# A change to a kernel

A Trainium2 kernel in Tile for eight cores. Each change is traced through the code before it is run; then its result is given, and at the end why.

## The inputs

From the reference program:

~~~python
kernel_name = 'mk_sandwich_d1_jaxref_r4_a0256f'
_drawn_inputs = setup_float32
def setup_float32(seed: int=0):
    np.random.seed(seed)
    _w = jnp.asarray
    def _L0_attn_setup():
        import jax, jax.numpy as jnp
        import numpy as np
        B, T, HID = (16, 128, 256)
        NH, NKV, D = (8, 4, 128)
        THETA = 10000.0
        def _rotate_half(x):
            x1, x2 = (x[..., :x.shape[-1] // 2], x[..., x.shape[-1] // 2:])
            return jnp.concatenate((-x2, x1), axis=-1)
        key = jax.random.key(0)
        k0, k1, k2, k3, k4 = jax.random.split(key, 5)
        s = 0.02
        return {'hidden_states': jax.random.normal(k0, (B, T, HID), dtype=jnp.float32), 'Wq': s * jax.random.normal(k1, (HID, NH * D), dtype=jnp.float32), 'Wk': s * jax.random.normal(k2, (HID, NKV * D), dtype=jnp.float32), 'Wv': s * jax.random.normal(k3, (HID, NKV * D), dtype=jnp.float32), 'Wo': s * jax.random.normal(k4, (NH * D, HID), dtype=jnp.float32)}
    _L0_attn_in = _L0_attn_setup()
    def _L0_ffn_setup():
        import jax, jax.numpy as jnp
        import numpy as np
        N_EXPERTS = 8
        TOP_K = 2
        D_MODEL = 256
        HIDDEN = 1024
        ROUTED_H = 256
        BATCH, SEQ = (2, 1024)
        key = jax.random.key(0)
        ks = jax.random.split(key, 8)
        std = 0.02
        return {'x': jax.random.normal(ks[0], (BATCH, SEQ, D_MODEL), dtype=jnp.float32), 'w12': std * jax.random.normal(ks[1], (N_EXPERTS, 2 * ROUTED_H, D_MODEL), dtype=jnp.float32), 'w3': std * jax.random.normal(ks[2], (N_EXPERTS, D_MODEL, ROUTED_H), dtype=jnp.float32), 'shared_w1': std * jax.random.normal(ks[3], (HIDDEN, D_MODEL), dtype=jnp.float32), 'shared_w2': std * jax.random.normal(ks[4], (HIDDEN, D_MODEL), dtype=jnp.float32), 'shared_w3': std * jax.random.normal(ks[5], (D_MODEL, HIDDEN), dtype=jnp.float32), 'router_w': std * jax.random.normal(ks[6], (N_EXPERTS, D_MODEL), dtype=jnp.float32), 'expert_bias': jnp.zeros((N_EXPERTS,), dtype=jnp.float32)}
    _L0_ffn_in = _L0_ffn_setup()
    _d = {'L0_attn_hidden_states': _L0_attn_in['hidden_states'], 'L0_attn_Wq': _L0_attn_in['Wq'], 'L0_attn_Wk': _L0_attn_in['Wk'], 'L0_attn_Wv': _L0_attn_in['Wv'], 'L0_attn_Wo': _L0_attn_in['Wo'], 'L0_ffn_w12': _L0_ffn_in['w12'], 'L0_ffn_w3': _L0_ffn_in['w3'], 'L0_ffn_shared_w1': _L0_ffn_in['shared_w1'], 'L0_ffn_shared_w2': _L0_ffn_in['shared_w2'], 'L0_ffn_shared_w3': _L0_ffn_in['shared_w3'], 'L0_ffn_router_w': _L0_ffn_in['router_w'], 'L0_ffn_expert_bias': _L0_ffn_in['expert_bias']}
    _x0 = _d['L0_attn_hidden_states']
    _d['L0_attn_hidden_states'] = jax.random.normal(jax.random.fold_in(jax.random.key(0), 1), (16, 512, 256), dtype=_x0.dtype)
    del _x0
    return _d
def setup_float32(seed=0):
    import zlib
    import numpy as np
    out = dict(_drawn_inputs(seed))
    spreads = {'L0_ffn_expert_bias': (0.0, 0.1)}
    factors = {}
    for name, (base, spread) in spreads.items():
        noise = np.random.default_rng([zlib.crc32(name.encode()), seed]).standard_normal(out[name].shape)
        drawn = base * np.exp(spread * noise) if base else spread * noise
        out[name] = jnp.asarray(drawn.astype(out[name].dtype))
    for name, factor in factors.items():
        out[name] = (out[name] * factor).astype(out[name].dtype)
    return out
def setup_inputs():
    return {k: jnp.asarray(v).astype(jnp.bfloat16) for k, v in setup_float32(0).items()}
~~~

## The kernel

This version passes the check below. Parts that the changes do not touch are left out, as marked.

~~~python
from contextlib import ExitStack
import numpy as np
import ml_dtypes
import concourse.bass as bass
from concourse import mybir
from concourse.libnrt import PhysicalAddress, logical_to_physical_core_id
from concourse.replica_groups import get_dma_mask_from_physical
BF = mybir.dt.bfloat16
F = mybir.dt.float32
I32 = mybir.dt.int32
U32 = mybir.dt.uint32
ALU = mybir.AluOpType
ACT = mybir.ActivationFunctionType
ET = mybir.EngineType
AX = mybir.AxisListType
EPS = 1e-5
NH, NKV, T, HID, E = 8, 4, 512, 256, 8
SCALE = 1.0 / float(np.sqrt(128.0))
NT = 15
BAD_AT = 8191.5
def input_shard_spec():
    return {"L0_attn_hidden_states": (("core_a", "core_b", "hbm"), None, None)}
def bf16(a):
    return np.ascontiguousarray(a).astype(ml_dtypes.bfloat16)
def rope_tables():
    d = np.arange(64, dtype=np.float64) * 2.0 / 128.0
    inv = 1.0 / 10000.0**d
    ang = np.outer(inv, np.arange(T, dtype=np.float64))
    cos, sin = np.cos(ang), np.sin(ang)
    return np.stack([bf16(np.concatenate([cos, cos], 0)), bf16(np.concatenate([-sin, sin], 0))], 1)
def small_consts():
    return np.concatenate([bf16(np.eye(128)), bf16(np.triu(np.ones((128, 128)), 1)), bf16(np.ones((128, 128)))], 1)
def route_consts():
    row = np.concatenate([np.arange(8.0), np.arange(4) * 128.0, np.tril(np.ones((8, 8)), -1).ravel(), np.arange(15.0), [0.0]])
    return np.tile(row.astype(np.float32), (128, 1))
def kernel(tc, ins, outs):
# ... lines 37 to 42 left out
    XS = [nc.dram_tensor(f"xslots{b}", [NT * 128, 256], BF) for b in range(2)]
    YS = [nc.dram_tensor(f"yslots{b}", [NT * 128, 256], BF) for b in range(2)]
    es = ExitStack()
    with es:
        W = es.enter_context(tc.sbuf_pool(name="w", bufs=1))
        A = es.enter_context(tc.sbuf_pool(name="act", bufs=1))
        P = es.enter_context(tc.psum_pool(name="ps", bufs=1))
        att = ExitStack()
        Q = att.enter_context(tc.sbuf_pool(name="att", bufs=2))
        M = es.enter_context(tc.sbuf_pool(name="tmp", bufs=2, side="right"))
        def big(dt=F, n=1024):
            return P.tile([128, n], dt, name="big", tag="big", bufs=2)
        def sm(dt=F, n=512):
            return P.tile([128, n], dt, name="sm", tag="sm", bufs=4)
        es.enter_context(tc.manual_schedule(engines={ET.SP, ET.PE, ET.Pool, ET.DVE, ET.Activation}))
        xs = A.tile([128, 8, 256], BF, name="xs")
        xv = x.rearrange("(n p) d -> p n d", p=128)
        cst = W.tile([128, 384], BF, name="cst")
        wq = Q.tile([128, 2, 1024], BF, name="wq", bufs=1)
        wk = Q.tile([128, 2, 512], BF, name="wk", bufs=1)
        wv = Q.tile([128, 2, 512], BF, name="wv", bufs=1)
        cs = Q.tile([128, 2, T], BF, name="cs", bufs=1)
        wo = W.tile([128, 8, 256], BF, name="wo")
        rw = W.tile([8, 256], BF, name="rw")
        rc = W.tile([128, 92], F, name="rc")
        biasb = W.tile([128, 8], BF, name="biasb")
# ... lines 69 to 80 left out
        w1T = W.tile([128, 2, 1024], BF, name="w1T")
        w2T = W.tile([128, 2, 1024], BF, name="w2T")
        w3T = W.tile([128, 8, 256], BF, name="w3T")
        rT = W.tile([128, 2, 16], BF, name="rT")
        weT = W.tile([128, 8, 1536], BF, name="weT")
        neghalf = W.tile([128, 8], F, name="neghalf")
        epst = W.tile([128, 8], F, name="epst")
        zero = W.tile([128, 256], BF, name="zero")
        warm = W.tile([128, 1], F, name="warm")
# ... lines 90 to 92 left out
        nc.scalar.activation(out=warm[:], in_=epst[:, 0:1], func=ACT.Sqrt)
        pw = sm()
        for _ in range(18):
            nc.tensor.matmul(pw[:, 0:256], lhsT=zero[:, 0:128], rhs=zero[:], start=True, stop=True)
        vsb = Q.tile([128, 8, 4, 130], BF, name="vsb", bufs=1)
        nc.gpsimd.memset(vsb[:, :, :, 128:129], 1.0)
        def load_early():
            nc.sync.dma_start(out=wo[:], in_=ins["L0_attn_Wo"][:, :].rearrange("(k p) n -> p k n", p=128))
            nc.sync.dma_start_transpose(out=w1T[:], in_=ins["L0_ffn_shared_w1"][:, :])
            nc.sync.dma_start_transpose(out=w2T[:], in_=ins["L0_ffn_shared_w2"][:, :])
        def load_late():
            nc.sync.dma_start(out=rc[:], in_=rc_d[:, :])
            nc.sync.dma_start(out=biasb[:], in_=ins["L0_ffn_expert_bias"][:].rearrange("(o e) -> o e", o=1).broadcast_to([128, 8]))
            for b in range(2):
                nc.sync.dma_start(out=XS[b][:, :].rearrange("(n p) d -> p n d", p=128), in_=zero[:, None, :].broadcast_to([128, NT, 256]))
            nc.sync.dma_start_transpose(out=w3T[:], in_=ins["L0_ffn_shared_w3"][:, :])
            for e in range(8):
                nc.sync.dma_start_transpose(out=weT[:, e, 0:1024].rearrange("p (k h) -> p k h", k=2), in_=ins["L0_ffn_w12"][e, :, :])
                nc.sync.dma_start_transpose(out=weT[:, e, 1024:1536].rearrange("p (k h) -> p k h", k=2), in_=ins["L0_ffn_w3"][e, :, :])
        def rstd_into(r, var_ap, n):
            ve = M.tile([128, n], F, name="ve", tag=f"ve{n}", bufs=4)
            nc.gpsimd.tensor_tensor(out=ve[:], in0=var_ap, in1=epst[:, 0:n], op=ALU.add)
            nc.gpsimd.tensor_tensor(out=r[:], in0=ve[:], in1=neghalf[:, 0:n], op=ALU.pow)
        def rstd_of(var_ap, n, tag):
            r = A.tile([128, n], F, name="rs" + tag)
            rstd_into(r, var_ap, n)
            return r
        def stats_later(src, mv_out):
            st = M.tile([128, 6], F, name="st", bufs=6)
            nc.vector.bn_stats(out=st[:], in_=src)
            yield
            nc.vector.bn_aggr(out=mv_out, in_=st[:])
        def stats(src, mv_out):
            for _ in stats_later(src, mv_out):
                pass
        xT = Q.tile([128, 2, 1024], BF, name="xT", bufs=1)
        qk = Q.tile([128, 8, 3, T], BF, name="qk", bufs=1)
        def ln_in(b):
            mv = A.tile([128, 4, 2], F, name=f"mv1_{b}")
            xh = Q.tile([128, 4, 256], BF, name="xh")
            rs = M.tile([128, 4], F, name="rs1")
            for n in range(4):
                stats(xs[:, 4 * b + n, :], mv[:, n, :])
            nc.scalar.activation(out=rs[:], in_=mv[:, :, 1], func=ACT.Sqrt, bias=epst[:, 0:1])
            nc.vector.reciprocal(out=rs[:], in_=rs[:])
            for n in range(4):
                nc.vector.tensor_scalar(out=xh[:, n, :], in0=xs[:, 4 * b + n, :], scalar1=mv[:, n, 0:1], scalar2=rs[:, n : n + 1], op0=ALU.subtract, op1=ALU.mult)
            return xh
        def ln_turn(b, xh, hh):
            pt = sm(BF, 1024)
            for n in (2 * hh, 2 * hh + 1):
                for k in range(2):
                    o = k * 256 + (n - 2 * hh) * 128
                    nc.tensor.transpose(pt[:, o : o + 128], xh[:, n, k * 128 : (k + 1) * 128], ident)
            c0 = b * 512 + hh * 256
            nc.scalar.copy(out=xT[:, :, c0 : c0 + 256], in_=pt[:, 0:512].rearrange("p (k t) -> p k t", k=2))
        turning = []
        def turn_step():
            if turning:
                turning.pop(0)()
        def qk_chunk(b, c, pool_t2):
            p = big()
            for i in range(2):
                h = 2 * c + i
# ... lines 157 to 160 left out
            raw = Q.tile([128, 2, T], BF, name="raw", bufs=4)
            swp = Q.tile([128, 2, T], BF, name="swp", bufs=11)
            nc.scalar.copy(out=raw[:], in_=p[:].rearrange("p (i t) -> p i t", i=2))
            nc.sync.dma_start(out=swp[0:64], in_=raw[64:128])
            nc.sync.dma_start(out=swp[64:128], in_=raw[0:64])
# ... lines 166 to 168 left out
            def second():
                eng = nc.gpsimd if pool_t2 else nc.vector
                eng.tensor_tensor(out=swp[:], in0=swp[:], in1=sb, op=ALU.mult)
            def both():
                nc.vector.tensor_tensor(out=dst, in0=dst, in1=swp[:], op=ALU.add)
# ... lines 174 to 176 left out
            else:
                turning.append(lambda: (second(), both()))
        def v_tile(b, n):
            p = sm()
            for k in range(2):
                nc.tensor.matmul(p[:], lhsT=xT[:, k, (4 * b + n) * 128 : (4 * b + n + 1) * 128], rhs=wv[:, k, :], start=(k == 0), stop=(k == 1))
            nc.scalar.copy(out=vsb[:, 4 * b : 4 * b + 4, n, 0:128], in_=p[:].rearrange("p (g d) -> p g d", g=4))
        def qkv(b):
            for ci, c in enumerate([4, 0, 1, 5, 2, 3]):
                qk_chunk(b, c, ci in ((1, 3, 5), (1, 3))[b])
                yield
                if ci in (1, 2):
                    for n in (2 * ci - 2, 2 * ci - 1):
                        v_tile(b, n)
                        yield
        osb = A.tile([128, 8, 4, 2, 128], BF, name="osb")
        rl = A.tile([128, 2, 32], F, name="rl")
        rlv = rl[:].rearrange("p b (i h) -> p b i h", i=4)
        PARTS = ([(0, 512)], [(1, 384)], [(2, 256), (3, 128)])
        def attn(b):
            def score(g, widths, ptiles):
                p = big()
                tot = sum(w for _, w in widths)
                pt = Q.tile([128, 2, tot], BF, name=f"pt{widths[0][0]}", bufs=3)
                for i in range(2):
                    off = 0
                    for j, w in widths:
                        nc.tensor.matmul(p[:, i * 512 + off : i * 512 + off + w], lhsT=qk[:, 4 * b + g, 2, j * 128 : (j + 1) * 128], rhs=qk[:, 4 * b + g, i, j * 128 : 512], start=True, stop=True)
                        off += w
                nc.scalar.activation(out=pt[:], in_=p[:].rearrange("p (i t) -> p i t", i=2)[:, :, 0:tot], func=ACT.Exp, scale=SCALE)
                off = 0
                for j, w in widths:
                    nc.gpsimd.affine_select(out=pt[:, :, off : off + 128], in_=pt[:, :, off : off + 128], pattern=[[0, 2], [1, 128]], compare_op=ALU.is_ge, fill=0.0, base=0, channel_multiplier=-1)
                    ptiles.append((pt, off))
                    off += w
            def weighted(g, i, ptiles):
                po = sm()
                for h in range(2):
                    for j in range(i + 1):
                        pt, off = ptiles[j]
                        s = off + (i - j) * 128
                        nc.tensor.matmul(po[:, h * 129 : (h + 1) * 129], lhsT=pt[:, h, s : s + 128], rhs=vsb[:, 4 * b + g, j, 0:129], start=(j == 0), stop=(j == i))
                pov = po[:, 0:258].rearrange("p (h d) -> p h d", h=2)
                r2 = rlv[:, b, i, 2 * g : 2 * g + 2]
                nc.vector.reciprocal(out=r2, in_=pov[:, :, 128])
                yield
                nc.vector.tensor_tensor(out=osb[:, 4 * b + g, i, :, :], in0=pov[:, :, 0:128], in1=r2[:, :, None].broadcast_to([128, 2, 128]), op=ALU.mult)
            prev = []
            for w in PARTS:
                score(0, w, prev)
                yield []
            for g in range(4):
                cur = []
                for w, rows in zip(PARTS, ((0, 1), (2,), (3,))):
                    if g < 3:
                        score(g + 1, w, cur)
                    yield [weighted(g, i, prev) for i in rows]
                prev = cur
        def range_flag():
            ok = A.tile([128, 64], F, name="ok")
            okb = A.tile([128, 64], BF, name="okb")
            flat = rl[:].rearrange("p b n -> p (b n)")
            nc.vector.tensor_scalar(out=ok[:], in0=flat, scalar1=1e-20, scalar2=None, op0=ALU.is_ge)
            nc.vector.scalar_tensor_tensor(out=okb[:], in0=flat, scalar=1e30, in1=ok[:], op0=ALU.is_le, op1=ALU.mult)
            yield
            pf = sm()
            nc.tensor.matmul(pf[0:1, 0:64], lhsT=ones[:, 0:1], rhs=okb[:], start=True, stop=True)
            cnt = A.tile([1, 1], F, name="okc")
            nc.vector.tensor_reduce(out=cnt[:], in_=pf[0:1, 0:64], axis=AX.X, op=ALU.add)
            bad = flag["bad"] = A.tile([1, 1], I32, name="bad")
            nc.vector.tensor_scalar(out=bad[:], in0=cnt[:], scalar1=BAD_AT, scalar2=None, op0=ALU.is_lt)
            yield
        flag = {}
        def one(ap):
            return ap.rearrange("p o d -> p (o d)")
        def one2(ap):
            return ap.rearrange("p o q d -> p (o q d)")
        def attn_true_max():
            with tc.For_i(0, 8) as bg:
                with tc.For_i(0, 2) as r:
                    for i in range(4):
                        n = (i + 1) * 128
                        p = sm()
                        nc.tensor.matmul(p[:, 0:n], lhsT=one2(qk[:, bass.ds(bg, 1), bass.ds(r, 1), i * 128 : n]), rhs=one(qk[:, bass.ds(bg, 1), 2, 0:n]), start=True, stop=True)
                        s = Q.tile([128, 512], F, name="fs", tag="swp", bufs=11)
                        nc.scalar.copy(out=s[:, 0:n], in_=p[:, 0:n])
                        nc.gpsimd.affine_select(out=s[:, i * 128 : n], in_=s[:, i * 128 : n], pattern=[[-1, 128]], compare_op=ALU.is_ge, fill=-3.0e38, base=0, channel_multiplier=1)
                        m = M.tile([128, 1], F, name="fm")
                        nc.vector.tensor_reduce(out=m[:], in_=s[:, 0:n], axis=AX.X, op=ALU.max)
                        nc.vector.tensor_scalar(out=s[:, 0:n], in0=s[:, 0:n], scalar1=m[:], scalar2=None, op0=ALU.subtract)
                        pe = Q.tile([128, 1024], BF, name="fp", tag="raw", bufs=4)
                        nc.scalar.activation(out=pe[:, 0:n], in_=s[:, 0:n], func=ACT.Exp, scale=SCALE)
                        tp = sm(BF, 1024)
                        for j in range(i + 1):
                            nc.tensor.transpose(tp[:, j * 128 : (j + 1) * 128], pe[:, j * 128 : (j + 1) * 128], ident)
                        ts = Q.tile([128, 1024], BF, name="ft", tag="raw", bufs=4)
                        nc.vector.tensor_copy(out=ts[:, 0:n], in_=tp[:, 0:n])
                        po = sm()
                        for j in range(i + 1):
                            nc.tensor.matmul(po[:, 0:129], lhsT=ts[:, j * 128 : (j + 1) * 128], rhs=one(vsb[:, bass.ds(bg, 1), j, 0:129]), start=(j == 0), stop=(j == i))
                        rr = M.tile([128, 1], F, name="fr")
                        nc.vector.reciprocal(out=rr[:], in_=po[:, 128:129])
                        nc.vector.tensor_scalar(out=one2(osb[:, bass.ds(bg, 1), i, bass.ds(r, 1), :]), in0=po[:, 0:128], scalar1=rr[:], scalar2=None, op0=ALU.mult)
        def post_again():
            with tc.For_i(0, 4) as i:
                pt = sm(BF, 1024)
                for h in range(8):
                    nc.tensor.transpose(pt[:, h * 128 : (h + 1) * 128], one(osb[:, h // 2, bass.ds(i, 1), h % 2, :]), ident)
                oT = Q.tile([128, 8, 128], BF, name="fo", tag="swp", bufs=11)
                nc.scalar.copy(out=oT[:], in_=pt[:].rearrange("p (h t) -> p h t", h=8))
                pa = sm()
                for h in range(8):
                    nc.tensor.matmul(pa[:, 0:256], lhsT=oT[:, h, :], rhs=wo[:, h, :], start=(h == 0), stop=(h == 7))
                ma, mb = M.tile([128, 2], F, name="fma"), M.tile([128, 2], F, name="fmb")
                ra, rb = M.tile([128, 1], F, name="fra"), M.tile([128, 1], F, name="frb")
                xa = M.tile([128, 256], F, name="fxa", bufs=1)
                stats(pa[:, 0:256], ma[:])
                rstd_into(ra, ma[:, 1:2], 1)
                nc.vector.scalar_tensor_tensor(out=xa[:], in0=pa[:, 0:256], scalar=ra[:], in1=one(xs[:, bass.ds(i, 1), :]), op0=ALU.mult, op1=ALU.add)
                stats(xa[:], mb[:])
                rstd_into(rb, mb[:, 1:2], 1)
                nc.vector.tensor_copy(out=one(x1[:, bass.ds(i, 1), :]), in_=xa[:])
                nc.vector.scalar_tensor_tensor(out=nca[:, bass.ds(i, 1)], in0=ma[:, 0:1], scalar=-1.0, in1=ra[:], op0=ALU.mult, op1=ALU.mult)
                xb = M.tile([128, 256], BF, name="fxb", bufs=1)
                nc.vector.tensor_scalar(out=xb[:], in0=xa[:], scalar1=mb[:, 0:1], scalar2=rb[:], op0=ALU.subtract, op1=ALU.mult)
                nc.vector.tensor_copy(out=one(xh2[:, bass.ds(i, 1), :]), in_=xb[:])
                pf = sm(BF, 1024)
                for k in range(2):
                    nc.tensor.transpose(pf[:, k * 128 : (k + 1) * 128], xb[:, k * 128 : (k + 1) * 128], ident)
                for k in range(2):
                    nc.scalar.copy(out=x2T[:, k, bass.ds(i * 128, 128)], in_=pf[:, k * 128 : (k + 1) * 128])
        def shared_h_again(b, units):
            hs = hs_of[b]
            with tc.For_i(0, units) as j:
                p = big()
                for half in range(2):
                    for k in range(2):
                        nc.tensor.matmul(p[:, half * 512 : (half + 1) * 512], lhsT=(w1T, w2T)[half][:, k, bass.ds(j * 128, 128)], rhs=x2T[:, k, b * 512 : (b + 1) * 512], start=(k == 0), stop=(k == 1))
                s = M.tile([128, 512], BF, name="silu", bufs=3)
                nc.scalar.activation(out=s[:], in_=p[:, 0:512], func=ACT.Silu)
                nc.vector.tensor_tensor(out=one(hs[:, bass.ds(j, 1), :]), in0=s[:], in1=p[:, 512:1024], op=ALU.mult)
        x1 = A.tile([128, 8, 256], F, name="x1")
        nca = A.tile([128, 8], F, name="nca")
        xh2 = A.tile([128, 8, 256], BF, name="xh2")
        x2T = A.tile([128, 2, 1024], BF, name="x2T")
        turns = {}
        def post(b, order):
            mva = A.tile([128, 4, 2], F, name=f"mva{b}")
            mvb = A.tile([128, 4, 2], F, name=f"mvb{b}")
            oTs, pas, rsa = {}, {}, {}
            def turn(i):
                pt = sm(BF, 1024)
                for h in range(8):
                    nc.tensor.transpose(pt[:, h * 128 : (h + 1) * 128], osb[:, 4 * b + h // 2, i, h % 2, :], ident)
                if i not in oTs:
                    oTs[i] = M.tile([128, 8, 128], BF, name="oT", bufs=4)
                nc.scalar.copy(out=oTs[i][:], in_=pt[:].rearrange("p (h t) -> p h t", h=8))
                yield
            turns[b] = turn
            rsb = {}
            def project(i):
                n = 4 * b + i
                pa = pas[i] = sm()
                for h in range(8):
                    nc.tensor.matmul(pa[:, 0:256], lhsT=oTs[i][:, h, :], rhs=wo[:, h, :], start=(h == 0), stop=(h == 7))
                yield from stats_later(pa[:, 0:256], mva[:, i, :])
                if "P" not in order:
                    rsa[i] = rstd_of(mva[:, i, 1:2], 1, f"a{n}")
            def residual(i):
                n = 4 * b + i
                nc.vector.scalar_tensor_tensor(out=x1[:, n, :], in0=pas[i][:, 0:256], scalar=rsa[i][:], in1=xs[:, n, :], op0=ALU.mult, op1=ALU.add)
                nc.vector.scalar_tensor_tensor(out=nca[:, n : n + 1], in0=mva[:, i, 0:1], scalar=-1.0, in1=rsa[i][:], op0=ALU.mult, op1=ALU.mult)
                yield
                yield from stats_later(x1[:, n, :], mvb[:, i, :])
                if "P" not in order:
                    rsb[i] = rstd_of(mvb[:, i, 1:2], 1, f"b{n}")
            def both(mv, rs, tag, j):
                r = rstd_of(mv[:, 2 * j : 2 * j + 2, 1], 2, f"{tag}{b}{j}")
                for q in range(2):
                    rs[2 * j + q] = r[:, q : q + 1]
                yield
            def normal(i):
                n = 4 * b + i
                nc.vector.tensor_scalar(out=xh2[:, n, :], in0=x1[:, n, :], scalar1=mvb[:, i, 0:1], scalar2=rsb[i][:], op0=ALU.subtract, op1=ALU.mult)
                yield
            def flip(i):
                n = 4 * b + i
                pt = sm(BF, 1024)
                for k in range(2):
                    nc.tensor.transpose(pt[:, k * 128 : (k + 1) * 128], xh2[:, n, k * 128 : (k + 1) * 128], ident)
                nc.scalar.copy(out=x2T[:, :, n * 128 : (n + 1) * 128], in_=pt[:, 0:256].rearrange("p (k t) -> p k t", k=2))
                yield
            fs = {"T": turn, "A": project, "B": residual, "C": normal, "F": flip, "P": lambda j: both(mva, rsa, "p", j), "Q": lambda j: both(mvb, rsb, "q", j)}
            for slot in order.split():
                yield [fs[slot[0]](int(slot[1]))]
        gate = A.tile([128, 8, 2], F, name="gate")
        idx = A.tile([128, 8, 2], I32, name="idx")
        eis = {}
        keep = {}
        def kept(name, b, shape, dt, pool=A):
            if (name, b) not in keep:
                keep[name, b] = pool.tile(shape, dt, name=f"{name}{b}", bufs=1)
            return keep[name, b]
        def route(b):
            pr = sm()
            for i in range(4):
                for k in range(2):
                    nc.tensor.matmul(pr[:, i * 8 : (i + 1) * 8], lhsT=x2T[:, k, (4 * b + i) * 128 : (4 * b + i + 1) * 128], rhs=rT[:, k, 0:8], start=(k == 0), stop=(k == 1))
            sc = kept("sc", b, [128, 4, 8], F)
            nc.scalar.activation(out=sc[:], in_=pr[:, 0:32].rearrange("p (i e) -> p i e", i=4), func=ACT.Tanh, scale=0.5)
            yield
            nc.vector.tensor_scalar(out=sc[:], in0=sc[:], scalar1=0.5, scalar2=0.5, op0=ALU.mult, op1=ALU.add)
            sel = M.tile([128, 4, 8], F, name="sel")
            nc.vector.tensor_tensor(out=sel[:], in0=sc[:], in1=biasb[:, None, :].broadcast_to([128, 4, 8]), op=ALU.add)
            m8 = M.tile([128, 4, 8], F, name="m8")
            mi = M.tile([128, 4, 8], U32, name="mi")
            for i in range(4):
                nc.vector.max(out=m8[:, i, :], in_=sel[:, i, :])
            for i in range(4):
                nc.vector.max_index(out=mi[:, i, :], in_max=m8[:, i, :], in_values=sel[:, i, :])
            yield
            mf = M.tile([128, 4, 2], F, name="mf")
            nc.vector.tensor_copy(out=mf[:], in_=mi[:, :, 0:2])
            oh = kept("oh", b, [128, 4, 2, 8], F)
            nc.vector.tensor_tensor(out=oh[:], in0=mf[:, :, :, None].broadcast_to([128, 4, 2, 8]), in1=rc[:, None, None, 0:8].broadcast_to([128, 4, 2, 8]), op=ALU.is_equal)
            ohs = kept("ohs", b, [128, 4, 8], BF)
            nc.vector.tensor_tensor(out=ohs[:], in0=oh[:, :, 0, :], in1=oh[:, :, 1, :], op=ALU.add)
            yield
            pc = sm()
            for i in range(4):
                nc.tensor.matmul(pc[:, 32:40], lhsT=ones, rhs=ohs[:, i, :], start=(i == 0), stop=(i == 3))
            for i in range(4):
                nc.tensor.matmul(pc[:, i * 8 : i * 8 + 8], lhsT=upper, rhs=ohs[:, i, :], start=True, stop=(i == 0))
                for q in range(i):
                    nc.tensor.matmul(pc[:, i * 8 : i * 8 + 8], lhsT=ones, rhs=ohs[:, q, :], start=False, stop=(q == i - 1))
            gt = M.tile([128, 8, 4], F, name="gt")
            nc.vector.tensor_tensor(out=gt[:], in0=pc[:, 32:40, None].broadcast_to([128, 8, 4]), in1=rc[:, None, 8:12].broadcast_to([128, 8, 4]), op=ALU.is_gt)
            nt = kept("nt", b, [128, 8], F)
            nc.vector.tensor_reduce(out=nt[:], in_=gt[:], axis=AX.X, op=ALU.add)
            yield
            cm = M.tile([128, 8, 8], F, name="cm")
            nc.vector.tensor_tensor(out=cm[:], in0=nt[:, None, :].broadcast_to([128, 8, 8]), in1=rc[:, 12:76].rearrange("p (a b) -> p a b", a=8), op=ALU.mult)
            first = kept("first", b, [128, 8], F)
            nc.vector.tensor_reduce(out=first[:], in_=cm[:], axis=AX.X, op=ALU.add)
            pm = kept("pm", b, [128, 4, 8], F)
            nc.vector.scalar_tensor_tensor(out=pm[:], in0=first[:, None, :].broadcast_to([128, 4, 8]), scalar=128.0, in1=pc[:, 0:32].rearrange("p (i e) -> p i e", i=4), op0=ALU.mult, op1=ALU.add)
            yield
            pp = M.tile([128, 4, 2, 8], F, name="pp")
            nc.vector.tensor_tensor(out=pp[:], in0=oh[:], in1=pm[:, :, None, :].broadcast_to([128, 4, 2, 8]), op=ALU.mult)
            pf = M.tile([128, 4, 2], F, name="pf")
            nc.vector.tensor_reduce(out=pf[:], in_=pp[:], axis=AX.X, op=ALU.add)
            nc.vector.tensor_copy(out=idx[:, 4 * b : 4 * b + 4, :], in_=pf[:])
            yield
        def route_ids(b):
            nt, first, oh, sc = (keep[name, b] for name in ("nt", "first", "oh", "sc"))
            last = M.tile([1, 8], F, name="last")
            nc.vector.tensor_tensor(out=last[:], in0=first[0:1, :], in1=nt[0:1, :], op=ALU.add)
            le = M.tile([1, 15, 8], F, name="le")
            nc.vector.tensor_tensor(out=le[:], in0=rc[0:1, 76:91, None].broadcast_to([1, 15, 8]), in1=last[:, None, :].broadcast_to([1, 15, 8]), op=ALU.is_ge)
            ef = M.tile([1, 16], F, name="ef")
            nc.vector.tensor_reduce(out=ef[:, 0:15], in_=le[:], axis=AX.X, op=ALU.add)
            ei = A.tile([1, 16], I32, name=f"ei{b}")
            nc.vector.tensor_scalar(out=ei[:, 0:15], in0=ef[:, 0:15], scalar1=7.0, scalar2=None, op0=ALU.min)
            eis[b] = ei
            yield
            tg = M.tile([128, 4, 2, 8], F, name="tg")
            nc.vector.tensor_tensor(out=tg[:], in0=oh[:], in1=sc[:, :, None, :].broadcast_to([128, 4, 2, 8]), op=ALU.mult)
            nc.vector.tensor_reduce(out=gate[:, 4 * b : 4 * b + 4, :], in_=tg[:], axis=AX.X, op=ALU.add)
            yield
        def route_scatter(b):
            sc_ins = []
            for i in range(4):
                for k in range(2):
                    n = 4 * b + i
                    d = nc.gpsimd.indirect_dma_start(out=XS[b][:, :], out_offset=bass.IndirectOffsetOnAxis(ap=idx[:, n, k : k + 1], axis=0), in_=xh2[:, n, :], in_offset=None)
                    for q in sc_ins:
                        tc.declare_no_dep(d.ins, q, reason="every (token, choice) has a slot of its own")
                    sc_ins.append(d.ins)
                    yield
        osend = A.tile([128, 8, 256], BF, name="osend")
        hs_of = {}
        late = []
        def flush():
            while late:
                late.pop(0)()
        def shared_h(b):
            ts = slice(b * 512, (b + 1) * 512)
            hs = hs_of[b] = kept("hs", b, [128, 8, 512], BF, C if b else A)
            def unit(j):
                if b and j % 3 == 2:
                    p = [sm(), sm()]
                else:
                    pb = big()
                    p = [pb[:, 0:512], pb[:, 512:1024]]
                for half in range(2):
                    for k in range(2):
                        wsrc = (w1T if half == 0 else w2T)[:, k, j * 128 : (j + 1) * 128]
                        nc.tensor.matmul(p[half][:, 0:512], lhsT=wsrc, rhs=x2T[:, k, ts], start=(k == 0), stop=(k == 1))
                s = M.tile([128, 512], BF, name="silu", bufs=3)
                nc.scalar.activation(out=s[:], in_=p[0][:, 0:512], func=ACT.Silu)
                flush()
                late.append(lambda: nc.vector.tensor_tensor(out=hs[:, j, :], in0=s[:], in1=p[1][:, 0:512], op=ALU.mult))
            for j in range(8):
                unit(j)
                yield
        def shared_y(b, i, js=range(8), stop=False, py=None):
            py = py or sm()
            for j in js:
                nc.tensor.matmul(py[:, 0:256], lhsT=hs_of[b][:, j, i * 128 : (i + 1) * 128], rhs=w3T[:, j, :], start=(j == 0), stop=stop and j == 7)
            return py
        def sparse_load(b, between=lambda a, z: None):
            xg = []
            for a, z in ((0, 4), (4, 8), (8, 12), (12, 15)):
                xg.append(C.tile([128, 2, (z - a) * 128], BF, name=f"xg{a}", bufs=1))
                nc.sync.dma_start_transpose(out=xg[-1][:], in_=XS[b][a * 128 : z * 128, :])
                between(a, z)
            return xg
        def expert_load(b, tiles):
            for a in range(tiles[0], tiles[-1] + 1, 4):
                z = min(a + 4, tiles[-1] + 1)
                _, vals = nc.values_load_multi_w_load_instructions(eis[b][0:1, a:z], engines=[ET.SP], min_val=0, max_val=7, skip_runtime_bounds_check_because="a count of experts clamped to 7")
                for t in range(a, z):
                    we[b, t] = C.tile([128, 1024], BF, name=f"we{t}", bufs=1)
                    nc.sync.dma_start(out=we[b, t][:], in_=weT[:, bass.ds(vals[t - a], 1), 0:1024].rearrange("p o m -> p (o m)"))
        we = {}
        def sparse(b, xg):
            pairs = [(t, min(2, NT - t)) for t in range(0, NT, 2)]
            hps, ev = {}, {}
            def load_ids(u):
                if u < len(pairs):
                    t0, w = pairs[u]
                    _, vals = nc.values_load_multi_w_load_instructions(eis[b][0:1, t0 : t0 + w], engines=[ET.PE], min_val=0, max_val=7, skip_runtime_bounds_check_because="a count of experts clamped to 7")
                    ev.update({t0 + q: v for q, v in enumerate(vals)})
            def up(u):
                t0, w = pairs[u]
                p = big()
                for q in range(w):
                    t = t0 + q
# ... lines 515 to 519 left out
                s = M.tile([128, 2, 256], BF, name="silu", bufs=3)
                nc.scalar.activation(out=s[:, 0:w, :], in_=pv[:, 0:w, 0:256], func=ACT.Silu)
                hps[u] = C.tile([128, 2, 256], BF, name="hp", bufs=4)
                nc.vector.tensor_tensor(out=hps[u][:, 0:w, :], in0=s[:, 0:w, :], in1=pv[:, 0:w, 256:512], op=ALU.mult)
            def down(u):
                t0, w = pairs[u]
                py = sm()
                for q in range(w):
                    for k in range(2):
                        nc.tensor.matmul(py[:, q * 256 : (q + 1) * 256], lhsT=hps[u][:, q, k * 128 : (k + 1) * 128], rhs=weT[:, bass.ds(ev[t0 + q], 1), 1024 + k * 256 : 1024 + (k + 1) * 256].rearrange("p o m -> p (o m)"), start=(k == 0), stop=(k == 1))
                ys = C.tile([128, 2, 256], BF, name="ys", bufs=3)
                nc.scalar.copy(out=ys[:, 0:w, :], in_=py[:, 0 : 256 * w].rearrange("p (q d) -> p q d", d=256))
                (nc.sync if b and u >= 6 else nc.scalar).dma_start(out=YS[b][t0 * 128 : (t0 + w) * 128, :].rearrange("(q p) d -> p q d", p=128), in_=ys[:, 0:w, :])
            load_ids(0)
            load_ids(1)
            yield
            for u in range(len(pairs) + 2):
                load_ids(u + 2)
                if u < len(pairs):
                    up(u)
                if u >= 2:
                    down(u - 2)
                yield
        def gather(b, i):
            yg = C.tile([128, 2, 256], BF, name="yg", bufs=4)
            for k in range(2):
                n = 4 * b + i
                nc.gpsimd.indirect_dma_start(out=yg[:, k, :], out_offset=None, in_=YS[b][:, :], in_offset=bass.IndirectOffsetOnAxis(ap=idx[:, n, k : k + 1], axis=0))
            return yg
        mvy = A.tile([128, 8, 2], F, name="mvy")
        rsy = {}
        def gate_diag(n):
            dg = C.tile([128, 2, 128], BF, name="dg", bufs=8)
            for k in range(2):
                nc.vector.tensor_scalar(out=dg[:, k, :], in0=ident, scalar1=gate[:, n, k : k + 1], scalar2=None, op0=ALU.mult)
            return dg
        def add_routed(n, py, dg, yg, tail, held=None):
            if held is not None:
                nc.tensor.matmul(py[:, 0:256], lhsT=ident, rhs=held, start=True, stop=False)
            for k in range(2):
                nc.tensor.matmul(py[:, 0:256], lhsT=dg[:, k, :], rhs=yg[:, k, :], start=False, stop=(k == 1))
            stats(py[:, 0:256], mvy[:, n, :])
            if tail:
                rsy[n] = A.tile([128, 1], F, name=f"rsy{n}")
                nc.scalar.activation(out=rsy[n][:], in_=mvy[:, n, 1:2], func=ACT.Sqrt, bias=epst[:, 0:1])
            else:
                rsy[n] = rstd_of(mvy[:, n, 1:2], 1, f"y{n}")
        def finish(n, py, tail=False):
            if tail:
                z = C.tile([128, 256], F, name="z")
                nc.vector.reciprocal(out=rsy[n][:], in_=rsy[n][:])
                nc.vector.tensor_scalar(out=z[:], in0=py[:, 0:256], scalar1=mvy[:, n, 0:1], scalar2=rsy[n][:], op0=ALU.subtract, op1=ALU.mult)
                nc.vector.tensor_tensor(out=osend[:, n, :], in0=z[:], in1=x1[:, n, :], op=ALU.add)
                return
            acc = C.tile([128, 256], F, name="acc")
            cb = M.tile([128, 1], F, name="cb")
            nc.vector.scalar_tensor_tensor(out=acc[:], in0=py[:, 0:256], scalar=rsy[n][:], in1=x1[:, n, :], op0=ALU.mult, op1=ALU.add)
            nc.vector.scalar_tensor_tensor(out=cb[:], in0=mvy[:, n, 0:1], scalar=rsy[n][:], in1=nca[:, n : n + 1], op0=ALU.mult, op1=ALU.subtract, reverse1=True)
            nc.scalar.activation(out=osend[:, n, :], in_=acc[:], func=ACT.Identity, bias=cb[:])
        def together(gens):
            gens = list(gens)
            while gens:
                for g in list(gens):
                    if next(gens[gens.index(g)], gens) is gens:
                        gens.remove(g)
        def group(gen, count=1):
            return [g for _ in range(count) for g in next(gen, None) or ()]
        def step(gen, count=1):
            for _ in range(count):
                together(next(gen, None) or ())
        def drain(gen):
            for gens in gen:
                together(gens or ())
        def own_store(a, z):
            nc.sync.dma_start(out=out[a * 128 : z * 128, :].rearrange("(n p) d -> p n d", p=128), in_=osend[:, a:z, :])
        xh_0 = ln_in(0)
        ln_turn(0, xh_0, 0)
        ln_turn(0, xh_0, 1)
        xh_1 = ln_in(1)
        nc.scalar.activation(out=warm[:], in_=epst[:, 0:1], func=ACT.Exp)
        q0, q1 = qkv(0), qkv(1)
        step(q0, 2)
        ln_turn(1, xh_1, 0)
        step(q0, 2)
        ln_turn(1, xh_1, 1)
        step(q0, 2)
        for _ in range(4):
            turn_step()
            step(q0)
        for _ in range(10):
            turn_step()
            step(q1)
        load_early()
        a0 = attn(0)
        for t in range(15):
            turn_step()
            step(a0)
        while turning:
            turn_step()
        load_late()
        prt = sm(BF, 1024)
        for k in range(2):
            nc.tensor.transpose(prt[:, k * 16 : k * 16 + 8], rw[:, k * 128 : (k + 1) * 128], ident[0:8, 0:8])
        nc.vector.tensor_copy(out=rT[:, :, 0:8], in_=prt[:, 0:32].rearrange("p (k e) -> p k e", k=2)[:, :, 0:8])
        a1, p0, r0 = attn(1), post(0, "T0 T1 A0 T2 A1 B0 T3 A2 B1 C0 A3 B2 C1 F0 B3 C2 F1 C3 F2 F3"), route(0)
        for t in range(15):
            front = group(p0, 2)
            together(front + group(a1))
            if t == 14:
                step(r0)
        drain(a1)
        h0, f, p1 = shared_h(0), range_flag(), post(1, "T0 T1 T2 T3 A0 A1 P0 A2 B0 B1 A3 Q0 P1 C0 C1 B2 B3 F0 F1 Q1 C2 C3 F2 F3")
        step(f)
        step(r0)
        step(h0)
        step(f)
        step(r0)
        step(p1, 2)
        step(r0)
        step(h0)
        step(r0, 2)
        step(h0)
        flush()
        rv = nc.values_load(flag["bad"][0:1, 0:1], min_val=0, max_val=1, skip_runtime_bounds_check_because="a comparison result")
        with tc.If(rv > 0):
            attn_true_max()
            post_again()
            shared_h_again(0, 3)
            together([turns[1](0), turns[1](1)])
            again = route(0)
            step(again, 6)
        att.close()
        C = es.enter_context(tc.sbuf_pool(name="moe", bufs=2))
        nc.scalar.activation(out=warm[:], in_=epst[:, 0:1], func=ACT.Silu)
        r1 = route(1)
        r0i, r0s = route_ids(0), route_scatter(0)
        step(r0i)
        expert_load(0, range(NT))
        ysh = C.tile([128, 4, 256], BF, name="ysh", bufs=1)
        pys = {}
        def early_y():
            for js in (range(5), range(5, 6)):
                for i in range(2):
                    pys[i] = shared_y(0, i, js, py=pys.get(i))
                    yield
        def held_y(i):
            py = shared_y(0, i, *((range(6, 8), True, pys[i]) if i < 2 else (range(8), True)))
            nc.scalar.copy(out=ysh[:, i, :], in_=py[:, 0:256])
        L = {"y": early_y(), "r": r1, "p": p1, "s": r0s, "i": r0i, "h": h0, "f": iter(lambda: flush(), 1)}
        for slot in "s s p p s p p p s s p pp p p p h h pp f s s s h pp pp p f h y y pp f h pp y y r f r r i".split():
            together([g for what in slot for g in group(L[what])])
        drain(h0)
        flush()
        drain(r0s)
        drain(r0i)
        xg0 = sparse_load(0)
        s0 = sparse(0, xg0)
        for i in range(3):
            held_y(i)
        step(s0)
        step(r1, 3)
        held_y(3)
        r1i, r1s = route_ids(1), route_scatter(1)
        drain(r1s)
        step(s0)
        step(r1i)
        expert_load(1, range(0, 2))
        for u in range(1, 4):
            step(s0)
            expert_load(1, range(2 * u, 2 * u + 2))
        step(s0)
        drain(r1i)
        step(s0, 3)
        xg1 = sparse_load(1, lambda a, z: expert_load(1, range(8 + a // 2, min(10 + a // 2, NT))))
        s1, h1 = sparse(1, xg1), shared_h(1)
        step(s1)
        step(h1)
        step(s0)
        step(h1)
        step(s0)
        step(h1)
        flush()
        step(s1)
        drain(s0)
        step(s1)
        yg0 = [gather(0, i) for i in range(4)]
        dg0 = [gate_diag(i) for i in range(4)]
        pys = {}
        def routed_0(i):
            pys[i] = sm()
            add_routed(i, pys[i], dg0[i], yg0[i], False, held=ysh[:, i, :])
        step(s1)
        dgs = []
        for i in range(4):
            dgs.append(gate_diag(4 + i))
            step(s1)
        routed_0(0)
        step(s1)
        routed_0(1)
        step(s1)
        finish(0, pys[0])
        routed_0(2)
        step(s1)
        drain(s1)
        routed_0(3)
# ... lines 725 to 727 left out
        rx = [osb[:].rearrange("p a b c d -> p (a b c d)")[:, 0:7168], C.tile([128, 7168], BF, name="rx", bufs=1)[:]]
# ... lines 729 to 731 left out
        with tc.collective(replica_groups=[list(range(8))], shared_outs=rx, shared_ins=[xg1[-1][:]], sems=len(pieces)) as cc:
            def ship(sends, takes):
                for arm in tc.SwitchCoreId([ET.Pool, ET.SP]):
                    rank = arm.logical % 8
                    base = arm.logical - rank
                    def phys(r):
                        return PhysicalAddress.from_phys(logical_to_physical_core_id(base + r, arm.node_id_4), node_id=arm.node_id_4)
                    if rank:
                        for pi in sends:
                            a, z = pieces[pi]
                            dst = phys(0)
                            cc.remote_dma(
# ... lines 744 to 747 left out
                                routing_id=dst.rid,
                                dma_engine_mask=get_dma_mask_from_physical(arm.pa.phys, dst.phys),
                            )
                        continue
                    own_store(pieces[takes[0]][0], pieces[takes[-1]][1]) if takes[-1] < 2 else None
                    if 0 in takes:
                        cc.wait_entry_barrier(synchronizes=[])
                    tot = sum(bin(get_dma_mask_from_physical(phys(r).phys, arm.pa.phys)).count("1") for r in range(1, 8))
                    for pi in takes:
                        a, z = pieces[pi]
# ... lines 758 to 781 left out
~~~

## The check

Each version is built for the chip and then run in the instruction-level simulator with its race detector on. The run must end, and the outputs must be finite and agree with the reference within bounds. A version can fail by a data race, a semaphore race, a deadlock, NaN or inf, wrong values, a read of memory that it has not written, or a refusal by the build. The simulator fills memory that was never written with NaN and refuses most reads of bytes that still belong to an earlier tile. Tile gives a tile its slot at its first write; tiles of one tag take their slots in the order in which the code first writes them, while other ready work may be reordered; a deadlock over slots is found when the kernel is built.

## Change 1, to the kernel above

~~~diff
--- before.py
+++ after.py
@@ -319,7 +319,7 @@
         nca = A.tile([128, 8], F, name="nca")
         xh2 = A.tile([128, 8, 256], BF, name="xh2")
         x2T = A.tile([128, 2, 1024], BF, name="x2T")
-        turns = {}
+        stages = {}
         def post(b, order):
             mva = A.tile([128, 4, 2], F, name=f"mva{b}")
             mvb = A.tile([128, 4, 2], F, name=f"mvb{b}")
@@ -332,11 +332,12 @@
                     oTs[i] = M.tile([128, 8, 128], BF, name="oT", bufs=4)
                 nc.scalar.copy(out=oTs[i][:], in_=pt[:].rearrange("p (h t) -> p h t", h=8))
                 yield
-            turns[b] = turn
             rsb = {}
             def project(i):
                 n = 4 * b + i
-                pa = pas[i] = sm()
+                if i not in pas:
+                    pas[i] = sm()
+                pa = pas[i]
                 for h in range(8):
                     nc.tensor.matmul(pa[:, 0:256], lhsT=oTs[i][:, h, :], rhs=wo[:, h, :], start=(h == 0), stop=(h == 7))
                 yield from stats_later(pa[:, 0:256], mva[:, i, :])
@@ -367,8 +368,9 @@
                 nc.scalar.copy(out=x2T[:, :, n * 128 : (n + 1) * 128], in_=pt[:, 0:256].rearrange("p (k t) -> p k t", k=2))
                 yield
             fs = {"T": turn, "A": project, "B": residual, "C": normal, "F": flip, "P": lambda j: both(mva, rsa, "p", j), "Q": lambda j: both(mvb, rsb, "q", j)}
+            stages[b] = lambda slots: [fs[slot[0]](int(slot[1])) for slot in slots.split()]
             for slot in order.split():
-                yield [fs[slot[0]](int(slot[1]))]
+                yield stages[b](slot)
         gate = A.tile([128, 8, 2], F, name="gate")
         idx = A.tile([128, 8, 2], I32, name="idx")
         eis = {}
@@ -628,24 +630,29 @@
             if t == 14:
                 step(r0)
         drain(a1)
-        h0, f, p1 = shared_h(0), range_flag(), post(1, "T0 T1 T2 T3 A0 A1 P0 A2 B0 B1 A3 Q0 P1 C0 C1 B2 B3 F0 F1 Q1 C2 C3 F2 F3")
+        before = "T0 T1 T2 T3 A0 A1"
+        h0, f, p1 = shared_h(0), range_flag(), post(1, before + " P0 A2 B0 B1 A3 Q0 P1 C0 C1 B2 B3 F0 F1 Q1 C2 C3 F2 F3")
         step(f)
+        step(p1)
+        step(r0)
+        step(p1)
+        step(r0)
+        step(f)
+        step(p1)
         step(r0)
         step(h0)
-        step(f)
+        step(r0)
+        step(p1)
         step(r0)
         step(p1, 2)
-        step(r0)
-        step(h0)
-        step(r0, 2)
-        step(h0)
         flush()
         rv = nc.values_load(flag["bad"][0:1, 0:1], min_val=0, max_val=1, skip_runtime_bounds_check_because="a comparison result")
         with tc.If(rv > 0):
             attn_true_max()
             post_again()
-            shared_h_again(0, 3)
-            together([turns[1](0), turns[1](1)])
+            shared_h_again(0, 1)
+            for g in stages[1](before):
+                together([g])
             again = route(0)
             step(again, 6)
         att.close()
@@ -666,7 +673,7 @@
             py = shared_y(0, i, *((range(6, 8), True, pys[i]) if i < 2 else (range(8), True)))
             nc.scalar.copy(out=ysh[:, i, :], in_=py[:, 0:256])
         L = {"y": early_y(), "r": r1, "p": p1, "s": r0s, "i": r0i, "h": h0, "f": iter(lambda: flush(), 1)}
-        for slot in "s s p p s p p p s s p pp p p p h h pp f s s s h pp pp p f h y y pp f h pp y y r f r r i".split():
+        for slot in "p p s s p p p s p p s s pp h pp f h pp f s s s p h pp f h pp y y f h y y f h r f r h r f i".split():
             together([g for what in slot for g in group(L[what])])
         drain(h0)
         flush()
~~~

### Trace

1. Hunks in order, effects only.
- `turns = {}` becomes `stages = {}`; `turns[b] = turn` goes.
- `project` reuses `pas[i]` (tag `sm`, PSUM, 4 slots) when it exists.
- `stages[b]` is a lambda that builds the stage generators; the loop yields `stages[b](slot)`.
- Before the `If`: `post(1)` (its `oT`, `sm`, `mva`) advances further, `h0` less (`hs`, `silu`, `big`), with `r0` and `f` interleaved anew.
- Inside the `If`: `shared_h_again(0, 1)` replaces 3 units, and `stages[1](before)` replaces the two turns.
- The slot string that orders `p`, `s`, `h`, `f`, `y`, `r`, `i` is rewritten.

2. The name `stages`. The assignment runs at the first `next` of `post(1)`, which is the first `step(p1)`, ahead of the `If`. `fs` is bound on the line above it. Each single slot gives a one-element list, the same shape as the old `[fs[slot[0]](int(slot[1]))]`. The two printed uses of `turns` are both removed, so no printed reader is left behind.

3. Does the new prologue leave each generator where the `If` expects it?
- `p1`: three single steps, one more, then `step(p1, 2)`: T0 T1 T2 T3 A0 A1, exactly `before`.
- `r0`: one step at `t == 14`, then five: after T0, after T1, after T2, after `h0`, after T3. Total 6, and `route` has 6 yields, the last after `idx`. The rerun `step(again, 6)` covers the same.
- `f`: two steps. The second runs `flag["bad"] = A.tile(...)` and its write, ahead of `values_load`.
- `h0`: one step, so unit 0 only. `flush()` then issues its multiply into `hs[:, 0, :]`. `shared_h_again(0, 1)` redoes j = 0. The counts agree.

4. Can the `If` starve the `sm` tag? `pas[0]` and `pas[1]` are live across it, since B0 and B1 read them later. Two of the four slots remain. `attn_true_max` takes `p`, `tp`, `po` per trip; `p` is last read by `nc.scalar.copy(out=s...)` before `tp` is written, and `tp` by `tensor_copy(out=ts...)` before `po`. At most two are needed in that order. `post_again` takes `pt`, `pa`, `pf`, where `pt` ends with the copy to `oT`; `route(0)` takes `pr` then `pc`. Slots come from a free pool, so two suffice on the printed order.

5. Does the rerun of A0 and A1 leave correct data? T0 to T3 rewrite the existing `oTs[i]` from the recomputed `osb`; A0 and A1 rewrite `pas[0]`, `pas[1]` with `start=(h == 0)`, then `mva[:, 0:2, :]`. The Trainium skill's PSUM page says the first matmul of a group clears the written-bits of its bank and overwrites, so the old sums do not accumulate. Each `sm` tile is 2 KiB per partition, one whole bank, so no other group's bits are cleared. P0, the first reader of `mva`, comes after the `If`. Closed.

6. Slot string, letter `p`. The remaining stages are P0 A2 B0 B1 A3 Q0 P1 C0 C1 B2 B3 F0 F1 Q1 C2 C3 F2 F3, 18 of them. The string gives: `p p` = P0 A2; `p p p` = B0 B1 A3; `p p` = Q0 P1; then pairs C0 C1, B2 B3, F0 F1; `p` = Q1; pairs C2 C3, F2 F3. Total 18. No pair contains a stage and its input: P1 precedes B2 and B3, and Q1 precedes C2 and C3. The first `r` comes after F2 F3, so `route(1)` has all of `x2T[:, :, 512:1024]`.

7. Letters `s`, `r`, `h`. `s` occurs 2 + 1 + 2 + 3 = 8 times, the 8 scatters. `r` occurs 3 times, and `step(r1, 3)` later makes 6. `h` occurs 7 times; with unit 0 that makes units 0 to 7. Nothing is lost in count.

8. Letter `f` against `y`. The write of `hs[:, j, :]` is not issued by `unit(j)`. It is deferred by `late.append(lambda: nc.vector.tensor_tensor(out=hs[:, j, :], ...))` and issued by the next `flush()`, either in the next unit or at an `f`. By hand, after the `If`:
- first `h`: unit 1, its multiply pending; `pp f` issues it.
- second `h`: unit 2; `pp f` issues it.
- `s s s p h`: unit 3; `pp f` issues it.
- fourth `h`: unit 4, multiply pending in `late`.
- `pp`: F2 F3; neither `flip` nor `together` calls `flush`.
- `y`: what does it read?

9. `early_y` starts with `js = range(5)`, and `shared_y` runs `lhsT=hs_of[b][:, j, i * 128 : (i + 1) * 128]` for j = 0..4. At j = 4 the operand is `hs[:, 4, 0:128]`, and in the next `y` `hs[:, 4, 128:256]`. The only printed writer of that part outside the `If` is unit 4's lambda, still in `late`; the `f` that issues it stands after both `y`. The matmuls thus precede the write in traced order.

10. Could another write supply those bytes? `shared_h_again(0, 1)` covers only j = 0 and runs only if the flag is set. `hs` for b = 0 is made once by `kept("hs", b, ..., A)` with `bufs=1`, and none of the printed lines fills it. Could Tile order the matmul after the later multiply? Tile derives dependencies from traced order: the read comes first, so the multiply waits on the read as a write-after-read. The gap is real on every schedule.

11. Same question for the second round. After `f` (unit 4's multiply) comes `h` (unit 5, pending), then `y y` with `js = range(5, 6)`, reading `hs[:, 5, 0:128]` and `hs[:, 5, 128:256]`; the `f` comes after. These are unwritten too. In the old string units 3 and 4 ran as `h h pp f`, unit 5 was flushed before unit 6, and only then came `y y`, so the five chunks that it reads were written. The new order broke that.

12. Consequence. The matmuls into `pys[0]` and `pys[1]` read never-written SBUF; `held_y` copies `pys` to `ysh`, which `add_routed` puts into the output tiles. The order is explicit, so no race is needed. The parts left out of `qk_chunk`, `route_ids`, `ship` and `sparse` do not bear on this chain.

13. Weighing. Prologue, `If` and PSUM reuse hold up. The certain fault is the read of `hs[:, 4, ...]` before its deferred multiply, met at the first `y` of the new string. The likely report is a read of unwritten memory. The forecast is failure by an uninitialised read.

Verdict before the run: it reads memory that it has not written, or goes out of bounds (chance of passing: 4 in 100).

### Result

The version deadlocked.

~~~text
concourse.bass_interp.DeadlockException: Deadlock detected!
Tile sm_1231 (needed by I-1207, BassTileLoopBlock from kernel.py::255) is waiting for a slot of tag 'sm' (without tag= or offset=, a tile's tag is its name) of pool 'ps' (bufs=4); only 2 of that tag's slots are held (by sm_1174, sm_1186), but this control-flow block can't start until as many are free as its body uses.
If the tiles on a line above must be live at the same time, raise bufs= for their tag or give some of them another tag.
Core 0 deadlocked waiting for tile slot sm_1231 (space=PSUM, bytes=262144, tag=Some("sm_ps_101")) in instruction I-1207
Core 0, ins I-1327, BassTileLoopBlock from kernel.py::281 deadlocked waiting for instruction I-1326, InstTensorScalarPtr from kernel.py::279 to complete in instruction I-1327
Core 0, ins I-1327, BassTileLoopBlock from kernel.py::281 deadlocked waiting for instruction I-1251, InstTensorScalarPtr from kernel.py::279 to complete in instruction I-1327
Core 0, ins I-1327, BassTileLoopBlock from kernel.py::281 deadlocked waiting for instruction I-1221, BassTileBranchHintPlaceholder from kernel.py::256 to start in instruction I-1327
Core 0, ins I-1327, BassTileLoopBlock from kernel.py::281 deadlocked waiting for instruction I-1207, BassTileLoopBlock from kernel.py::255 to start in instruction I-1327
Core 0, ins I-1327, BassTileLoopBlock from kernel.py::281 deadlocked waiting for instruction I-1303, InstTensorCopy from kernel.py::262 to start in instruction I-1327
Core 0, ins I-1327, BassTileLoopBlock from kernel.py::281 deadlocked waiting for instruction I-1223, BassTileBranchHintPlaceholder from kernel.py::256 to start in instruction I-1327
Core 0, ins I-1327, BassTileLoopBlock from kernel.py::281 deadlocked waiting for instruction I-1212, BassTileBranchHintPlaceholde
~~~

## Trying a fix

The message, cut at its end, says that the outer `For_i` of `attn_true_max` cannot start: `sm` has 4 slots, 2 are held, and a loop block needs free at its start as many as its body uses. Its traced body makes `p`, `tp`, `po` for four `i`, 12 tiles over 4 slots. `A0 A1` in `before` set this off: `pas[0]` and `pas[1]` stay live across the `If` until `B0` and `B1`. Step 4's in-order count of two is wrong. A repair must free `sm` yet keep A0 and A1 early. All PSUM banks are used, so both sums belong in one `big` tile, one bank each; `attn_true_max` uses no `big`, and `shared_h_again` uses one. Steps 8 to 11 also found a real fault: each `y` round needs its `f` first.

~~~diff
--- before.py
+++ after.py
@@ -337,5 +337,9 @@
                 n = 4 * b + i
                 if i not in pas:
-                    pas[i] = sm()
+                    if b and i < 2:
+                        pb = big()
+                        pas[0], pas[1] = pb[:, 0:512], pb[:, 512:1024]
+                    else:
+                        pas[i] = sm()
                 pa = pas[i]
                 for h in range(8):
@@ -674,5 +678,5 @@
             nc.scalar.copy(out=ysh[:, i, :], in_=py[:, 0:256])
         L = {"y": early_y(), "r": r1, "p": p1, "s": r0s, "i": r0i, "h": h0, "f": iter(lambda: flush(), 1)}
-        for slot in "p p s s p p p s p p s s pp h pp f h pp f s s s p h pp f h pp y y f h y y f h r f r h r f i".split():
+        for slot in "p p s s p p p s p p s s pp h pp f h pp f s s s p h pp f h pp f y y h f y y h r f r h r f i".split():
             together([g for what in slot for g in group(L[what])])
         drain(h0)
~~~

No `sm` tile then lives across the `If`, so all 4 slots are free for its loops. One `big` slot stays held; the other serves unit 0 before the `If`, is freed by `flush()`, and suffices for the one tile of `shared_h_again`. B1 ends the hold before the next `h`. Chunks 4 and 5 are written before their `y` reads, with all letter counts kept. The risk is slot accounting at the `If`, or a fault the deadlock hid; both seem small. Chance of passing: 85 in 100.

The patched version passed the check.

The pass confirms that the build now places every tile and that outputs agree; the patched version was not run on a chip. It cures both faults, though no run tested either hunk alone. The cause's "must free `sm`" is too strong for `pas`: A0 and A1 could also stay in `sm` if the loops' tiles took slots elsewhere. One `big` slot is held from A0 to B1.

## Why change 1 failed

The message states the deciding rule: a control-flow block waits until as many slots of a tag are free as its body uses. The tiles `pas[0]` and `pas[1]` are last read by B0 and B1 after the `If`, so their slots cannot become free before the loop starts. Before the change only T0 and T1 of `post(1)` ran ahead of the `If`, and their `sm` tiles ended with the copies to `oTs`. For `hs`, a deferred write is ordered where `flush()` issues it, not at its `h`.

On a chip. The build stops while the instructions are being ordered, so no program exists and nothing reaches a chip.

The trace in hindsight. Step 4 went wrong. It counted the live holders correctly, then closed with "Slots come from a free pool, so two suffice on the printed order". That treats each tile in a loop body as taking a slot when it is first written, and never asks what a `For_i` block needs before it can start. The count of live tiles at one moment does not settle that; slots that the body uses were held from outside the block. Step 13 repeats the error in "Prologue, `If` and PSUM reuse hold up", and its forecast of an uninitialised read was not what the run reported. Step 12 also lists `route_ids` among the functions with parts left out, but that function is printed whole; nothing in its chain depends on this.

Steps 8 to 11 found a second fault that stands on a recount. No run shows it, because the build stopped first. The patched version does not have it: its string puts an `f` after the fourth `h` and another after the fifth, each ahead of the `y` pair that reads the unit.

To carry over. When a change keeps tiles of a tag live across a control-flow block such as a `For_i` that does not itself use them, subtract them from the tag's `bufs` and compare the rest with the number of the tag's slots that the body uses as a whole, since by the message the block starts only when that many slots are free. That number is at most the tag's `bufs`: the 12 `sm` tiles of this body share at most 4 slots.
